# A change to a kernel

A Trainium2 kernel in raw Bass. Each change is traced through the code before it is run; then its result is given, and at the end why.

## The inputs

From the reference program:

~~~python
kernel_name = 'mk_flamingo_gated_d1_seqx_r4_c88f54'
~~~

The reference program's inputs, by name, type and shape:

~~~text
x: float32 [32, 112, 256]
ctx_1024: float32 [32, 375, 256]
g_xattn: float32 [1]
g_ffn: float32 [1]
L0_xattn_Wq: float32 [256, 256]
L0_xattn_bq: float32 [256]
L0_xattn_Wk: float32 [256, 256]
L0_xattn_bk: float32 [256]
L0_xattn_Wv: float32 [256, 256]
L0_xattn_bv: float32 [256]
L0_xattn_Wo: float32 [256, 256]
L0_xattn_bo: float32 [256]
L0_xattn_w1: float32 [64, 3]
L0_xattn_b1: float32 [64]
L0_xattn_w2: float32 [64, 64]
L0_xattn_b2: float32 [64]
L0_xattn_w3: float32 [1, 64]
L0_xattn_b3: float32 [1]
L0_ffn_w_gate: float32 [1024, 256]
L0_ffn_w_up: float32 [1024, 256]
L0_ffn_w_down: float32 [256, 1024]
~~~

## The kernel

This version passes the check below. Parts that the changes do not touch are left out, as marked.

~~~python
import math
from contextlib import ExitStack
import concourse.bass as bass
from concourse import mybir
F32 = mybir.dt.float32
BF16 = mybir.dt.bfloat16
ALU = mybir.AluOpType
ACT = mybir.ActivationFunctionType
AX = mybir.AxisListType
B, SQ, SK, D = 32, 112, 375, 256
H, DK = 16, 16
P = 128
C = D // P
HG = P // DK
KC = 3
KR = P
KEYS = [min(KR, SK - c * KR) for c in range(KC)]
SKP = KC * KR
VW = 32
F = 1024
FC = F // P
DH = 64
LOG_T_MIN, LOG_T_MAX = math.log(0.1), math.log(10.0)
EPS = 1e-5
ROUND = 1.5 * 2.0 ** 23
FLT_MAX = 3.4028234663852886e38
TWO_ONES = 1.0 + 0x3F80 / 2.0 ** 23
PARTS = 3
K_STACK = [0, 1, 2, 0, 1, 0]
STACK = len(K_STACK) * DK
MROW = STACK
SLOTS = 8
RING = 4
KRING = 6
CRING = 6
VRING = 3
SRING = 8
K_AHEAD = 2
Q_AHEAD = 2
V_LAG = 2
BACK = 26
O_LAG = 4
P_LAG = 5
LN_GROUPS = [(0, 1), (1, 4), (4, 10)]
HOMED = 4
LN2 = math.log(2.0)
TILES = B * SQ // P
GROUP = 2
EARLY_TILES = 22
EARLY_GROUPS = EARLY_TILES // GROUP
HRING, XRING = 3, 6
XSC_MIN = 1e-5 * math.sqrt(EPS)
GROUPS = TILES // GROUP
TAIL = SLOTS * B + 2
def gated_block(nc, x_d, ctx_d, cst, out_d):
    qbounce = nc.dram_tensor("qbounce", (KRING, PARTS, DK * H, SQ), BF16).ap()
    x2_d = nc.dram_tensor("x2_dram", (B, SQ, D), F32).ap()
    x2_rows = x2_d.rearrange("b s d -> (b s) d")
    out_rows = out_d.rearrange("b s d -> (b s) d")
    es = ExitStack()
    with es:
        def sb(name, shape, dt=F32):
            return es.enter_context(nc.sbuf_tensor(name, shape, dt))
        def ps(name, shape, dt=F32):
            return es.enter_context(nc.psum_tensor(name, shape, dt))
        def sem(name):
            return es.enter_context(nc.semaphore(name))
# ... lines 68 to 74 left out
        ident, identb = sb("ident_sb", [P, P]), sb("identb_sb", [P, P], BF16)
# ... lines 76 to 82 left out
        room = sb("kst", [P, KRING * H * SKP // 2])
        stacks = room.ap().bitcast(BF16).rearrange("p (i h k) -> p i h k", i=KRING, h=H)
        kst = [stacks[0:MROW + PARTS, i] for i in range(KRING)]
# ... lines 86 to 100 left out
        rl, on, onn, ong = sb("rl", [SQ, H]), sb("on", [SQ, D]), sb("onn", [SQ, D]), sb("ong", [SQ, D])
# ... lines 102 to 104 left out
        LN_REST = LN_GROUPS[-1][1]
        PAIRS = (B - LN_REST) // 2
        x_in_pt = pt[0:SQ, :, :, :].rearrange("s a c q -> s (a c q)")
        passing = [x2[:, :, :], xt[0:SQ, :, :], xm[:, :, :]]
        def x_row(b):
            return x_in_pt[:, b * D:(b + 1) * D]
        FW = D * F // P
        gf, tgf, tgd = sb("gf_sb", [P, 1]), sb("tgf", [P, 1]), sb("tgd", [P, 1])
        raw_in_va = vas[:, :, :, :, :].rearrange("p i c h v -> p (i c h v)")
        wraw = [pt[:, :, :, :].rearrange("p a c q -> p (a c q)")[:, 0:FW], raw_in_va[:, 0:FW], raw_in_va[:, FW:2 * FW]]
        wq8 = [sb(f"wq8_{i}", [P, FW], BF16) for i in range(3)]
# ... lines 116 to 121 left out
        hmax, hsc, hinv, ysc = sb("hmax", [P, TILES]), sb("hsc", [P, TILES]), sb("hinv", [P, TILES]), sb("ysc", [P, TILES])
# ... lines 123 to 127 left out
        room_at = [0]
        def roomy(ring, elements, bf16=False):
            first = room_at[0]
            each = elements // 2 if bf16 else elements
            room_at[0] = first + ring * each
            view = room.ap().bitcast(BF16) if bf16 else room.ap()
            scale = 2 if bf16 else 1
            return [view[:, scale * (first + i * each):scale * (first + (i + 1) * each)] for i in range(ring)]
        sg, hh, hr = roomy(2, F), roomy(2, F), roomy(HRING, F)
        hq, hqt = roomy(HRING, F, True), roomy(2, F, True)
        yo, xr = roomy(2, D), roomy(XRING, D)
        def need(k):
            return (P * k + P - 1) // SQ
        def xqt(k):
            slot = k % EARLY_TILES
            home, at = (in_kp, slot) if slot < 17 else (in_kf, slot - 17)
            return home[:, at * D:(at + 1) * D].rearrange("p (c r) -> p c r", c=C)
        p_s = [ps(f"p_s{i}", [P, 2, 512]) for i in range(2)]
        p_t = [ps(f"p_t{i}", [P, 512]) for i in range(2)]
        p_o = ps("p_o", [P, 512])
        p_m = ps("p_m", [P, 512])
        RIDE, RIDE_H, RIDE_G = SK, H // 4 * SQ, H // 4 * SQ + 2 * H
# ... lines 150 to 155 left out
        OT_AT, XT_AT = 2, 0
        V_AT = {6: (0, V_LAG), 7: (1, V_LAG), 0: (2, V_LAG + 1)}
        V_COPY_AT = {7: (0, V_LAG), 0: (1, V_LAG + 1), 1: (2, V_LAG + 1)}
        last_ride = p_t[1][:, 0:C * SQ].rearrange("p (c q) -> p c q", c=C)
        tail_ride = p_s[0][:, 1, 0:C * SQ].rearrange("p (c q) -> p c q", c=C)
        p_g, p_u = p_s[0], p_s[1]
        p_ht = p_t[0].ap().bitcast(BF16)
        p_y = [p_o, p_m]
        def st_home(r, i):
            return p_s[1][:, i, :] if r + BACK >= TAIL and r % 2 == 1 else p_t[i][:, :]
        def ride_of(t, m5):
            return last_ride if m5 == B - 1 else tail_ride if t >= TAIL else ride[t % 2]
        def p_xq(i):
            home = p_s[0].ap().bitcast(BF16).rearrange("p b k -> p (b k)") if i < EARLY_GROUPS else p_t[1].ap().bitcast(BF16)
            return home[:, 0:GROUP * D].rearrange("p (g c r) -> p g c r", g=GROUP, c=C)
# ... lines 171 to 197 left out
        s_gfl, s_abs, s_tot, s_tn, s_scl, s_wqx, s_fw = (sem(f"s_f_{i}") for i in (
            "gate_loaded", "abs_sums", "total", "totals_chain", "scaled", "levels_chain", "levels"))
        s_xl2 = [sem(f"s_f_stat_tile{i}") for i in range(2)]
        s_bn2, s_ln2, s_sq2 = sem("s_f_bn"), sem("s_f_ln"), sem("s_f_sqrt")
        s_gl = [sem(f"s_f_x_group{i}") for i in range(2)]
        s_ag, s_gx, s_gr, s_gk, s_gq, s_gt, s_gc, s_gs = (sem(f"s_f_x_{i}") for i in ("means", "chain", "rounded", "clipped", "quant", "transposed", "copied", "scales"))
        s_g, s_u, s_sg, s_h, s_hmx, s_hsc, s_hinv, s_hr, s_hcl, s_hq = (sem(f"s_f_{i}") for i in (
            "gated", "up", "silu", "h", "hmax", "hscale", "hinverse", "hround", "hclip", "hquant"))
        s_ht, s_htc, s_y, s_ysc, s_yo = (sem(f"s_f_{i}") for i in ("ht", "ht_copied", "down", "yscale", "y"))
        s_xr = [sem(f"s_f_residual{i}") for i in range(XRING)]
        s_out = [sem(f"s_f_out{i}") for i in range(2)]
        WEIGHTS = 11
        PRP_ONES, PRP_ROWS, PRP_LN2, PRP_VA = 1, 3, 4, 4 + VRING
        WQ, IDB, TGBO, W1B = 2, 3, 4, 7
        WRAW_AT, ABS_AT, TOT_AT, VA_AT = (6, 0, 3), (13, 7, 10), 14, 19
        SCALE_AT, LEVELS_AT, SCALED = (18, 15, 16), (21, 16, 18), (3, 1, 2)
        PAIR_AT, PAIR_BN, PAIR_AGGR, ROWS_AT = 2, 8, 9, 9
        TN_TOT, TN_SCALE, TN_TGD = 2, 3, 4
        LN_DONE = 4 * len(LN_GROUPS)
        LN_VPE, LN_ALL = LN_DONE + 1, LN_DONE + 2
        LN_AT, LN_SQRT_AT, LN_RSTD_AT = (None, -16, -6), (None, -13, -4), (None, None, -4)
        FIRST_STACK, X2_AT = -10, -8
        REST_VAR, REST_SQRT, REST_RSTD = PAIR_AT + 3 * PAIRS + 5, PAIR_AT + 3 * PAIRS + 6, PAIR_AT + 3 * PAIRS + 8
        def ln_group(x):
            return next(i for i, (first, end) in enumerate(LN_GROUPS) if first <= x < end)
        def pair_at(t, lag):
            j, off = divmod(t - PAIR_AT - lag, 3)
            return j if off == 0 and 0 <= j < PAIRS else None
        def count(per_batch, n, extra=0):
            return per_batch * n + extra
        def ring_count(per_use, n, ring):
            return per_use * (n // ring + 1)
        ORDER = ["V2", "Q", "K0", "OP", "K1", "OB", "V0", "V1"]
        OF = {"Q": Q_AHEAD, "V0": -V_LAG, "V1": -V_LAG, "V2": -V_LAG - 1, "OP": -P_LAG, "K0": K_AHEAD, "K1": K_AHEAD, "OB": -O_LAG}
        FIRST, FIRST_KEYS = 2, {-16: (0, 0), -14: (0, 1), -12: (1, 0), -10: (1, 1)}
        def k_home(f, c):
            return p_t[c] if f < FIRST else p_m
        def active(piece, n):
            return 0 <= n + OF[piece] < B
        def emptied(piece, n):
            b = n + OF[piece]
            return {
                "Q": (s_qc, count(1, b, 1)),
                "V0": (s_vc, count(3, b, 1)), "V1": (s_vc, count(3, b, 2)), "V2": (s_vc, count(3, b, 3)),
                "K0": (s_kc, count(2, b, 1)), "K1": (s_kc, count(2, b, 2)),
                "OB": (s_on, count(1, b, 1)), "OP": (s_x2, count(1, b, 1)),
            }[piece]
        def before(piece, n):
            at = ORDER.index(piece)
            while n >= -K_AHEAD:
                at -= 1
                if at < 0:
                    n, at = n - 1, SLOTS - 1
                if n >= -K_AHEAD and active(ORDER[at], n) and not (ORDER[at] in ("K0", "K1") and n + K_AHEAD < FIRST):
                    return emptied(ORDER[at], n)
            return None
        def pair_of(n):
            return n % 2 == 0 and 2 <= n <= B
        BETWEEN = {SLOTS * (B + 3) + 4: 0, SLOTS * (B + 3) + 6: 1, SLOTS * (B + 3) + 7: 2, SLOTS * (B + 4) + 1: 3, SLOTS * (B + 4) + 3: 4, SLOTS * (B + 4) + 5: 5, SLOTS * (B + 5) + 6: 6}
        X_AT, SQ_AT = TAIL, 7
        VAR_AT, SQRT_AT, RSTD_AT, RSTD_LATE = SLOTS * B + 6, SLOTS * B + 7, SLOTS * (B + 3) + 2, 18
        LATE_AT = {8: EARLY_GROUPS, 11: EARLY_GROUPS + 1, 14: EARLY_GROUPS + 2}
        def group_at(t, lag):
            i, odd = divmod(t - X_AT - lag, 2)
            return i if odd == 0 and 0 <= i < EARLY_GROUPS else None
        def timeline(slot, tile):
            for t in range(-SLOTS * K_AHEAD, SLOTS * (B + P_LAG + 1) + 7):
                slot(t)
                if t in BETWEEN:
                    tile(BETWEEN[t])
            for s in range(len(BETWEEN), TILES + 6):
                tile(s)
        block = es.enter_context(nc.Block())
        @block.sync
        def _(sp):
            def load_ctx(b):
                sp.dma_start(ctxt[:, b % CRING], ctx_d[b].rearrange("(c p) k -> p c k", p=P)).then_inc(s_ctx[b % CRING], 16)
            def load_xa(b):
                sp.dma_start(xa[:, b % 2, :], x_d[b]).then_inc(s_xa[b % 2], 16)
            def load_w(dst, name, done):
                sp.dma_start(dst[:, :, :], cst[name].rearrange("(c p) o -> p c o", p=P)).then_inc(done, 16)
            def load_x(i):
                first, end = LN_GROUPS[i]
                sp.dma_start(x_in_pt[:, first * D:end * D].rearrange("s (b d) -> s b d", d=D), x_d[first:end].rearrange("b s d -> s b d")).then_inc(s_xs[i], 16)
# ... lines 282 to 288 left out
            def load_pair(j):
                if j >= len(passing):
                    sp.wait_ge(s_pbn, count(1, j - len(passing), 1))
                b = LN_REST + 2 * j
                sp.dma_start(passing[j % len(passing)], x_d[b:b + 2].rearrange("b s d -> s b d")).then_inc(s_xp[j % len(passing)], 16)
            def stack_first():
                for i, part in sorted(enumerate(K_STACK), key=lambda s: s[1]):
                    if i == part:
                        sp.wait_ge(*((s_kx, 1), (s_kx, 3), (s_kp2, 1))[part])
                    if i == 1:
                        bounce_q(0)
                    dst = kst[0][i * DK:(i + 1) * DK].rearrange("d (h c) k -> d h c k", c=C)[:, :, 0, 0:SK]
                    sp.dma_start(dst, kp[:, 0, 0, part, :]).then_inc(s_kst[0], 16)
            def stack_k(f, c):
                sp.wait_ge(s_kp2, count(2, f, c + 1))
                for i, part in enumerate(K_STACK):
                    dst = kst[f % KRING][i * DK:(i + 1) * DK].rearrange("d (h c) k -> d h c k", c=C)[:, :, c, 0:SK]
                    sp.dma_start(dst, kp[:, f % 2, c, part, :]).then_inc(s_kst[f % KRING], 16)
            def bounce_q(f):
                sp.wait_ge(s_qp2, count(1, f, 1))
                sp.dma_start(qbounce[f % KRING].rearrange("r (p c) q -> p r (c q)", c=C),
                             qp[:, f % 2].rearrange("p r c q -> p r (c q)")).then_inc(s_qd, 16)
            def load_group(i):
                if i >= 2:
                    sp.wait_ge(s_gx, count(4, i - 2, 1))
                for g in range(GROUP):
                    k = GROUP * i + g
                    sp.dma_start(xl[:, i % 2, g, :], x2_rows[P * k:P * (k + 1)]).then_inc(s_gl[i % 2], 16)
            def slot(t):
# ... lines 318 to 371 left out
                if p == 6 and 0 <= b < B:
                    sp.wait_ge(s_x2d[b % 2], ring_count(16, b, 2))
                    for k in range(TILES):
                        if need(k) == b:
# ... lines 376 to 380 left out
                i = group_at(t, -3)
                if i is not None:
                    if i == 0:
                        sp.wait_ge(s_vmm, count(3, 27, 3))
                    load_group(i)
            def tile(s):
                n = s - 5
                if 0 <= n < TILES:
                    sp.wait_ge(s_yo, count(1, n, 1))
                    sp.dma_start(out_rows[P * n:P * (n + 1)], yo[n % 2]).then_inc(s_out[n % 2], 16)
                n = s
                if 0 <= n < TILES:
                    if n == 0:
                        sp.wait_ge(s_st, 2 * SLOTS * B)
                    if n >= XRING:
                        sp.wait_ge(s_yo, count(1, n - XRING, 1))
                    sp.dma_start(xr[n % XRING], x2_rows[P * n:P * (n + 1)]).then_inc(s_xr[n % XRING], 16)
                if s + 1 in LATE_AT:
                    load_group(LATE_AT[s + 1])
            timeline(slot, tile)
            for i in range(2):
                sp.wait_ge(s_out[i], 16 * (TILES // 2))
        @block.gpsimd
        def _(pool):
            nc.gpsimd.memset(ones, 1.0).then_inc(s_prp, 1)
            pool.wait_ge(s_prp, PRP_ONES)
            nc.gpsimd.memset(stacks[0:MROW + PARTS, :, :, SK:SKP].rearrange("p i h k -> p (i h) k"), 0.0).then_inc(s_prp, 1)
            pool.wait_ge(s_prp, PRP_ONES + 1)
# ... lines 409 to 412 left out
            def split_k(b, c):
# ... lines 414 to 416 left out
                if b >= 2:
                    pool.wait_ge(s_kst[(b - 2) % KRING], ring_count(192, b - 2, KRING))
                hi, mid, lo = (kp[:, b % 2, c, i] for i in range(PARTS))
                done = count(6, b, 3 * c) if b == 0 else count(6, b, 3 * c - 3)
                nc.gpsimd.tensor_scalar(hi, kf[:, c], 1.0, 0.0, ALU.mult, ALU.add).then_inc(s_kx, 1)
                pool.wait_ge(s_kx, done + 1)
                nc.gpsimd.tensor_tensor(kf[:, c], kf[:, c], hi, ALU.subtract).then_inc(s_kx, 1)
                pool.wait_ge(s_kx, done + 2)
                nc.gpsimd.tensor_scalar(mid, kf[:, c], 1.0, 0.0, ALU.mult, ALU.add).then_inc(s_kx, 1)
                pool.wait_ge(s_kx, done + 3)
                nc.gpsimd.tensor_tensor(lo, kf[:, c], mid, ALU.subtract).then_inc(s_kp2, 1)
            def split_q(b):
# ... lines 429 to 432 left out
                done = count(3, b)
                nc.gpsimd.tensor_scalar(hi, qf[:, :, :], 1.0, 0.0, ALU.mult, ALU.add).then_inc(s_qx, 1)
                pool.wait_ge(s_qx, done + 1)
                pool.wait_ge(s_qs, count(1, b, 1))
                nc.gpsimd.tensor_tensor(qf[:, :, :], qf[:, :, :], hi, ALU.subtract).then_inc(s_qx, 1)
                pool.wait_ge(s_qx, done + 2)
                nc.gpsimd.tensor_scalar(mid, qf[:, :, :], 1.0, 0.0, ALU.mult, ALU.add).then_inc(s_qx, 1)
                pool.wait_ge(s_qx, done + 3)
                nc.gpsimd.tensor_tensor(lo, qf[:, :, :], mid, ALU.subtract).then_inc(s_qp2, 1)
            odd, even = float(SK // 2), float(SK - SK // 2)
            def slot(t):
# ... lines 444 to 479 left out
                    def upto(i):
                        pool.wait_ge(s_fx, 9 * (j - 1) + i)
# ... lines 482 to 508 left out
                if (p == 5 and n >= 0 or t == X2_AT) and 1 < n + 3 < B:
# ... lines 510 to 512 left out
                    if x >= HOMED:
                        pool.wait_ge(s_xa[x % 2], ring_count(16, x - HOMED, 2))
                    nc.gpsimd.tensor_scalar(xn[:, :], xa[:, x % 2, :] if x >= HOMED else x_row(x), mv[:, x, 0:1], rstd[:, x:x + 1], ALU.subtract, ALU.mult).then_inc(s_xn, 1)
                if p == 4 and 0 <= n + K_AHEAD < B:
                    split_k(n + K_AHEAD, 0)
                if p == 7 and 0 <= m < B:
                    pool.wait_ge(s_on, count(1, m, 1))
                    nc.gpsimd.tensor_scalar(onn[:, :], on[:, :], 0.0, -FLT_MAX, ALU.min, ALU.max).then_inc(s_onx, 1)
                    nc.gpsimd.tensor_scalar(on[:, :], on[:, :], FLT_MAX, 0.0, ALU.min, ALU.max).then_inc(s_onx, 1)
                    if m > 0:
                        pool.wait_ge(s_ott, count(1, m))
                    pool.wait_ge(s_onx, count(2, m, 2))
                    nc.gpsimd.tensor_tensor(ong[:, :], onn[:, :], on[:, :], ALU.add).then_inc(s_ong, 1)
                for i in range(3):
                    if t == LEVELS_AT[i]:
                        pool.wait_ge(s_scl, SCALED[i])
                        nc.gpsimd.tensor_scalar(wraw[i], wraw[i], ROUND + 1.0, ROUND - 1.0, ALU.min, ALU.max).then_inc(s_wqx, 1)
                    if t == LEVELS_AT[i] + 1:
                        pool.wait_ge(s_wqx, SCALED[i])
                        nc.gpsimd.tensor_scalar(wq8[i][:, :], wraw[i], 1.0, -ROUND, ALU.mult, ALU.add).then_inc(s_fw, 1)
                if t == VA_AT:
                    pool.wait_ge(s_fw, 2)
# ... lines 535 to 540 left out
            def quant_group(i):
                pool.wait_ge(s_gr, count(1, i, 1))
                if i == 0:
                    pool.wait_ge(s_qd, 16 * B)
                nc.gpsimd.tensor_scalar(fxn[:, i % 2], fxn[:, i % 2], ROUND + 127.0, ROUND - 128.0, ALU.min, ALU.max).then_inc(s_gk, 1)
                pool.wait_ge(s_gk, count(1, i, 1))
                if i >= 2:
                    pool.wait_ge(s_gt, count(1, i - 2, 1))
                nc.gpsimd.tensor_scalar(fxq[:, i % 2], fxn[:, i % 2], 1.0, -ROUND, ALU.mult, ALU.add).then_inc(s_gq, 1)
            def tile(s):
                n = s - 1
                if 0 <= n < TILES:
                    pool.wait_ge(s_hsc, count(1, n, 1))
                    if n == 0:
                        pool.wait_ge(s_tn, TN_TGD)
                    nc.gpsimd.tensor_tensor(ysc[:, n:n + 1], tgd[:, :], hsc[:, n:n + 1], ALU.mult).then_inc(s_ysc, 1)
                    pool.wait_ge(s_hr, count(1, n, 1))
                    if n >= HRING:
                        pool.wait_ge(s_ht, count(1, n - HRING, 1))
                    nc.gpsimd.tensor_scalar(hr[n % HRING], hr[n % HRING], ROUND + 127.0, ROUND - 128.0, ALU.min, ALU.max).then_inc(s_hcl, 1)
                    pool.wait_ge(s_hcl, count(1, n, 1))
                    nc.gpsimd.tensor_scalar(hq[n % HRING], hr[n % HRING], 1.0, -ROUND, ALU.mult, ALU.add).then_inc(s_hq, 1)
                if s - 2 in LATE_AT:
                    quant_group(LATE_AT[s - 2])
            timeline(slot, tile)
        @block.vector
        def _(dve):
            steps = [0]
            def chain(ins, done, at):
                steps[0] += 1
                ins.then_inc(done, 1)
                dve.wait_ge(done, at)
            def ln_stats(i):
                first, end = LN_GROUPS[i]
                dve.wait_ge(s_xs[i], 16)
                for b in range(first, end):
                    last = nc.vector.bn_stats(st1[:, b], x_row(b))
                chain(last, s_ln, count(4, i, 1))
                for b in range(first, end):
                    last = nc.vector.bn_aggr(mv[:, b], st1[:, b])
                chain(last, s_ln, count(4, i, 2))
                chain(nc.vector.tensor_scalar(vpe[0:SQ, first:end], mv[:, first:end, 1], EPS, None, ALU.add), s_ln, count(4, i, 3))
            def ln_rstd(i):
                first, end = LN_GROUPS[i]
                dve.wait_ge(s_lnq, i + 1)
                chain(nc.vector.reciprocal(rstd[:, first:end], sdev[0:SQ, first:end]), s_ln, count(4, i, 4))
# ... lines 587 to 592 left out
            def split_first_q():
                lo, mid, hi = (qp[:, 0, i] for i in range(PARTS))
                chain(nc.vector.tensor_copy(hi, qf[:, :, :]), s_qx, 1)
                dve.wait_ge(s_qs, 1)
                chain(nc.vector.tensor_tensor(qf[:, :, :], qf[:, :, :], hi, ALU.subtract), s_qx, 2)
                chain(nc.vector.tensor_copy(mid, qf[:, :, :]), s_qx, 3)
                nc.vector.tensor_tensor(lo, qf[:, :, :], mid, ALU.subtract).then_inc(s_qp2, 1)
            def split_first_k():
                hi, mid, lo = (kp[:, 0, 1, i] for i in range(PARTS))
                dve.wait_ge(s_kc, 2)
                chain(nc.vector.tensor_copy(hi, kf[:, 1]), s_kd, 1)
                chain(nc.vector.tensor_tensor(kf[:, 1], kf[:, 1], hi, ALU.subtract), s_kd, 2)
                chain(nc.vector.tensor_copy(mid, kf[:, 1]), s_kd, 3)
                dve.wait_ge(s_kp2, 1)
                nc.vector.tensor_tensor(lo, kf[:, 1], mid, ALU.subtract).then_inc(s_kp2, 1)
# ... lines 608 to 651 left out
                def copy_v(b, ch):
                    if ch == 0 and b == 0:
                        dve.wait_ge(s_prp, PRP_VA)
                    if ch == 0 and b >= VRING:
                        dve.wait_ge(s_pv, count(4, b - VRING, 4))
                    dve.wait_ge(s_vmm, count(3, b, ch + 1))
                    nc.vector.tensor_tensor(va[b % VRING][0:KEYS[ch], ch, :, 0:DK], p_m[0:KEYS[ch], 0:D].rearrange("k (h d) -> k h d", d=DK),
                                            bv[0:KEYS[ch], :].rearrange("k (h d) -> k h d", d=DK), ALU.add).then_inc(s_vc, 1)
# ... lines 660 to 745 left out
            def rows_var(first, end, j):
                dve.wait_ge(s_ag, end)
                nc.vector.tensor_scalar(vpe2[:, first:end], mv2[:, first:end, 1], EPS, None, ALU.add).then_inc(s_ln2, 1)
            def rows_scale(first, end, j):
                dve.wait_ge(s_sq2, j + 1)
                nc.vector.reciprocal(rstd2[:, first:end], sdev2[:, first:end]).then_inc(s_ln2, 1)
                dve.wait_ge(s_ln2, count(3, j, 2))
                dve.wait_ge(s_gx, count(4, end // GROUP))
                nc.vector.tensor_tensor(rstd2[:, first:end], rstd2[:, first:end], xsc[:, first:end], ALU.mult).then_inc(s_ln2, 1)
                dve.wait_ge(s_ln2, count(3, j, 3))
                nc.vector.tensor_scalar(gsc[:, first:end], rstd2[:, first:end], wtot[:, 0:1], None, ALU.mult).then_inc(s_gs, 1)
                nc.vector.tensor_scalar(usc[:, first:end], rstd2[:, first:end], wtot[:, 1:2], None, ALU.mult).then_inc(s_gs, 1)
            def x_group(i):
                of = slice(GROUP * i, GROUP * (i + 1))
                dve.wait_ge(s_gl[i % 2], ring_count(16 * GROUP, i, 2))
                dve.wait_ge(s_ag, GROUP * (i + 1))
                if i == 0:
                    dve.wait_ge(s_bn, SLOTS * B)
                if i >= 2:
                    dve.wait_ge(s_gq, count(1, i - 2, 1))
                for g in range(GROUP):
                    k = GROUP * i + g
                    last = nc.vector.tensor_scalar(fxn[:, i % 2, g], xl[:, i % 2, g], mv2[:, k, 0:1], None, ALU.subtract)
                last.then_inc(s_gx, 1)
                dve.wait_ge(s_gx, count(4, i, 1))
                nc.vector.tensor_reduce(xmax[:, of], fxn[:, i % 2], axis=AX.X, op=ALU.max, apply_absolute_value=True).then_inc(s_gx, 1)
                dve.wait_ge(s_gx, count(4, i, 2))
                nc.vector.tensor_scalar(xsc[:, of], xmax[:, of], XSC_MIN, 1.0 / 127.0, ALU.max, ALU.mult).then_inc(s_gx, 1)
                dve.wait_ge(s_gx, count(4, i, 3))
                nc.vector.reciprocal(xinv[:, of], xsc[:, of]).then_inc(s_gx, 1)
            def copy_group(i):
                dve.wait_ge(s_gt, count(1, i, 1))
                if i == 0:
                    dve.wait_ge(s_kp2, count(2, B - 1, 2))
                    for b in (B - 2, B - 1):
                        dve.wait_ge(s_kst[b % KRING], ring_count(192, b, KRING))
                for g in range(GROUP):
                    k = GROUP * i + g
                    if k >= EARLY_TILES:
                        dve.wait_ge(s_u, count(1, k - EARLY_TILES, 1))
                    last = nc.vector.tensor_copy(xqt(k), p_xq(i)[:, g])
                last.then_inc(s_gc, 1)
            def tile(s):
                if s == SQ_AT:
                    rows_var(EARLY_TILES, TILES, 1)
                if s == RSTD_LATE:
                    rows_scale(EARLY_TILES, TILES, 1)
                if s - 4 in LATE_AT:
                    copy_group(LATE_AT[s - 4])
                n = s - 5
                if 0 <= n < TILES:
                    dve.wait_ge(s_y, count(1, n, 1))
                    dve.wait_ge(s_ysc, count(1, n, 1))
                    dve.wait_ge(s_xr[n % XRING], ring_count(16, n, XRING))
                    if n >= 2:
                        dve.wait_ge(s_out[n % 2], ring_count(16, n - 2, 2))
                    nc.vector.scalar_tensor_tensor(out=yo[n % 2], in0=p_y[n % 2][:, 0:D], scalar=ysc[:, n:n + 1],
                                                   in1=xr[n % XRING], op0=ALU.mult, op1=ALU.add).then_inc(s_yo, 1)
                n = s
                if 0 <= n < TILES:
                    dve.wait_ge(s_sg, count(1, n, 1))
                    dve.wait_ge(s_u, count(1, n, 1))
                    dve.wait_ge(s_gs, 4 if n >= EARLY_TILES else 2)
                    if n >= 2:
                        dve.wait_ge(s_hr, count(1, n - 2, 1))
                    nc.vector.scalar_tensor_tensor(out=hh[n % 2].rearrange("p (b k) -> p b k", b=2), in0=p_u[:, :, :], scalar=usc[:, n:n + 1],
                                                   in1=sg[n % 2].rearrange("p (b k) -> p b k", b=2), op0=ALU.mult, op1=ALU.mult).then_inc(s_h, 1)
                    dve.wait_ge(s_h, count(1, n, 1))
                    nc.vector.tensor_reduce(hmax[:, n:n + 1], hh[n % 2], axis=AX.X, op=ALU.max, apply_absolute_value=True).then_inc(s_hmx, 1)
                    dve.wait_ge(s_hmx, count(1, n, 1))
                    nc.vector.tensor_scalar(hsc[:, n:n + 1], hmax[:, n:n + 1], 1e-5, 1.0 / 127.0, ALU.max, ALU.mult).then_inc(s_hsc, 1)
                    dve.wait_ge(s_hsc, count(1, n, 1))
                    nc.vector.reciprocal(hinv[:, n:n + 1], hsc[:, n:n + 1]).then_inc(s_hinv, 1)
                if s in LATE_AT:
                    x_group(LATE_AT[s])
            timeline(slot, tile)
        @block.scalar
        def _(act):
            def load_w(dst, name, done):
                act.dma_start(dst[:, :, :], cst[name].rearrange("(c p) o -> p c o", p=P)).then_inc(done, 16)
            def load(dst, name, done):
                act.dma_start(dst[:, :], cst[name]).then_inc(done, 16)
            def root(first, end):
                nc.scalar.activation(sdev[0:SQ, first:end], vpe[0:SQ, first:end], ACT.Sqrt).then_inc(s_lnq, 1)
            def stack_first():
                act.wait_ge(s_prp, PRP_ONES + 1)
                for i, part in sorted(enumerate(K_STACK), key=lambda s: s[1]):
                    if i == part:
                        act.wait_ge(*((s_kd, 1), (s_kd, 3), (s_kp2, 2))[part])
                    dst = kst[0][i * DK:(i + 1) * DK].rearrange("d (h c) k -> d h c k", c=C)[:, :, 1, 0:SK]
                    act.dma_start(dst, kp[:, 0, 1, part, :]).then_inc(s_kst[0], 16)
# ... lines 837 to 844 left out
            def slot(t):
# ... lines 846 to 866 left out
                def copy_k():
                    c = (p - 3) // 2
                    if f == 0 and c == 0:
                        act.wait_ge(s_bk, 16)
                    act.wait_ge(s_kmm, count(2, f, c + 1))
                    if f > 0:
                        act.wait_ge(s_kp2, count(2, f - 1, c + 1))
                    nc.scalar.activation(kf[:, c], k_home(f, c)[:, 0:SK], ACT.Identity, bias=bk[:, c:c + 1],
                                         accum_out=sumk[:, f % SRING, c:c + 1]).then_inc(s_kc, 1)
# ... lines 876 to 916 left out
                if 0 <= r < SLOTS * B:
# ... lines 918 to 920 left out
                    for i in range(2):
# ... lines 922 to 927 left out
                        nc.scalar.activation(pt[:, (2 * r + i) % 8], st_home(r, i)[:, 0:KC * SQ].rearrange("k (c q) -> k c q", c=KC), ACT.Exp,
                                             scale=ct[:, nr % RING, h:h + 1]).then_inc(s_e2, 1)
                if 0 <= t - 1 < SLOTS * B:
                    ne, pe_ = divmod(t - 1, SLOTS)
# ... lines 932 to 941 left out
                for i in range(3):
                    if t == ABS_AT[i]:
                        act.wait_ge(s_wl[i], 16)
                        nc.scalar.activation(wq8[i][:, :], wraw[i], ACT.Abs, accum_out=wsum[:, i:i + 1]).then_inc(s_abs, 1)
                    if t == SCALE_AT[i]:
                        act.wait_ge(s_tn, TN_SCALE)
                        nc.scalar.activation(wraw[i], wraw[i], ACT.Copy, scale=wscale[:, i:i + 1], bias=ROUND).then_inc(s_scl, 1)
                if p == 6 and pair_of(n):
                    act.wait_ge(s_h1, n // 2)
                    if n == 2:
                        act.wait_ge(s_w, 16 * WEIGHTS)
                    if n > 2:
                        act.wait_ge(s_h2, n // 2 - 1)
                    nc.scalar.activation(hid1[:, :], t_h1, ACT.Gelu, bias=b1[:, 0:1]).then_inc(s_g1, 1)
                i = group_at(t, 1)
                if i is not None:
                    round_group(i)
            def round_group(i):
                act.wait_ge(s_gx, count(4, i, 4))
                for g in range(GROUP):
                    k = GROUP * i + g
                    last = nc.scalar.activation(fxn[:, i % 2, g], fxn[:, i % 2, g], ACT.Copy, scale=xinv[:, k:k + 1], bias=ROUND)
                last.then_inc(s_gr, 1)
            def tile(s):
                n = s
                if 0 <= n < TILES:
                    act.wait_ge(s_g, count(1, n, 1))
                    act.wait_ge(s_gs, 4 if n >= EARLY_TILES else 2)
                    if n >= 2:
                        act.wait_ge(s_h, count(1, n - 2, 1))
                    nc.scalar.activation(sg[n % 2].rearrange("p (b k) -> p b k", b=2), p_g[:, :, :], ACT.Silu, scale=gsc[:, n:n + 1]).then_inc(s_sg, 1)
                n = s - 1
                if 0 <= n < TILES:
                    act.wait_ge(s_hinv, count(1, n, 1))
                    if n >= HRING:
                        act.wait_ge(s_hq, count(1, n - HRING, 1))
                    nc.scalar.activation(hr[n % HRING], hh[n % 2], ACT.Copy, scale=hinv[:, n:n + 1], bias=ROUND).then_inc(s_hr, 1)
                n = s - 3
                if 0 <= n < TILES:
                    act.wait_ge(s_ht, count(1, n, 1))
                    if n >= 2:
                        act.wait_ge(s_y, count(1, n - 2, 1))
                    nc.scalar.copy(hqt[n % 2], p_ht).then_inc(s_htc, 1)
                if s - 1 in LATE_AT:
                    round_group(LATE_AT[s - 1])
                if s == SQ_AT:
                    act.wait_ge(s_ln2, 4)
                    nc.scalar.activation(sdev2[:, EARLY_TILES:TILES], vpe2[:, EARLY_TILES:TILES], ACT.Sqrt).then_inc(s_sq2, 1)
            timeline(slot, tile)
        @block.tensor
        def _(pe):
# ... lines 993 to 995 left out
            def take(piece, n):
                free = before(piece, n)
                if free is not None:
                    pe.wait_ge(*free)
            def first_key(f, c):
                if f == 0 and c == 0:
                    pe.wait_ge(s_wk, 16)
                if c == 0:
                    pe.wait_ge(s_ctx[f], 16)
                if f > 0:
                    pe.wait_ge(s_kc, count(2, f - 1, c + 1))
                for k in range(C):
                    last = nc.tensor.matmul(p_t[c][:, 0:SK], wk[:, k, c * P:(c + 1) * P], ctxt[:, f, k, :], start=(k == 0), stop=(k == C - 1))
                last.then_inc(s_kmm, 1)
            def slot(t):
# ... lines 1011 to 1013 left out
                if t >= 2:
                    pe.wait_ge(s_e1, min(t - 1, SLOTS * B))
                if p == OT_AT and 0 <= m5 < B:
                    pe.wait_ge(s_ong, count(1, m5, 1))
# ... lines 1018 to 1153 left out
                if p == 7 and pair_of(n):
                    pe.wait_ge(s_g2, n // 2)
                    mm(t_h3, w3b[:, :], hid2[:, :], start=True, stop=True).then_inc(s_h3, 1)
                if t == TOT_AT:
                    pe.wait_ge(s_abs, 3)
                    pe.wait_ge(s_prp, PRP_ONES)
                    mm(p_t[0][:, 0:3], ones, wsum[:, :], start=True, stop=True).then_inc(s_tot, 1)
                i = group_at(t, 3)
                if i is not None:
# ... lines 1163 to 1165 left out
            def transpose_group(i):
                pe.wait_ge(s_gq, count(1, i, 1))
                if i > 0:
                    pe.wait_ge(s_gc, count(1, i))
                for g in range(GROUP):
                    for c in range(C):
                        last = nc.tensor.transpose(p_xq(i)[:, g, c, :], fxq[:, i % 2, g, c * P:(c + 1) * P], identb[:, :])
                last.then_inc(s_gt, 1)
            def product(dst, wm, n):
                for hf in range(2):
                    for k in range(C):
                        last = nc.tensor.matmul(dst[:, hf, :], xqt(n)[:, k, :], wq8[wm][:, k * F + hf * 512:k * F + (hf + 1) * 512],
                                                start=(k == 0), stop=(k == C - 1))
                return last
            def tile(s):
                n = s
                if 0 <= n < TILES:
                    pe.wait_ge(s_gc, count(1, n // GROUP, 1))
                    if n == 0:
                        pe.wait_ge(s_gc, EARLY_GROUPS)
                        pe.wait_ge(s_otc, B - 1)
                        pe.wait_ge(s_fw, 3)
                    else:
                        pe.wait_ge(s_sg, count(1, n))
                    product(p_g, 0, n).then_inc(s_g, 1)
                n = s - 3
                if 0 <= n < TILES:
                    pe.wait_ge(s_hq, count(1, n, 1))
                    if n > 0:
                        pe.wait_ge(s_htc, count(1, n))
                    for c in range(FC):
                        last = nc.tensor.transpose(p_ht[:, c * P:(c + 1) * P], hq[n % HRING][:, c * P:(c + 1) * P], identb[:, :])
                    last.then_inc(s_ht, 1)
                n = s
                if 0 <= n < TILES:
                    if n == 0:
                        pe.wait_ge(s_e2, 2 * SLOTS * B)
                    else:
                        pe.wait_ge(s_h, count(1, n))
                    product(p_u, 1, n).then_inc(s_u, 1)
                n = s - 4
                if 0 <= n < TILES:
                    pe.wait_ge(s_htc, count(1, n, 1))
                    if n == 0:
                        pe.wait_ge(s_oc, B)
                    elif n == 1:
                        pe.wait_ge(s_x2, B)
                    else:
                        pe.wait_ge(s_yo, count(1, n - 2, 1))
                    for k in range(FC):
                        last = nc.tensor.matmul(p_y[n % 2][:, 0:D], hqt[n % 2][:, k * P:(k + 1) * P], wq8[2][:, k * D:(k + 1) * D], start=(k == 0), stop=(k == FC - 1))
                    last.then_inc(s_y, 1)
                if s - 3 in LATE_AT:
                    if LATE_AT[s - 3] == EARLY_GROUPS:
                        pe.wait_ge(s_otc, B)
                    transpose_group(LATE_AT[s - 3])
            timeline(slot, tile)
def kernel(x, ctx_1024, g_xattn, g_ffn, L0_xattn_Wq, L0_xattn_bq, L0_xattn_Wk, L0_xattn_bk, L0_xattn_Wv, L0_xattn_bv,
# ... lines 1224 to 1228 left out
    def rows(a, n=P):
        a = np.asarray(a).reshape(-1)
        return np.broadcast_to(a, (n, a.size))
    def by_tile(w):
        w = np.asarray(w)
        return w.reshape(HG, C, DK, -1).transpose(1, 2, 0, 3).reshape(D, -1)
    arrays = {
# ... lines 1236 to 1245 left out
        "ident": np.eye(P, dtype=np.float32), "hmask": np.tile(np.eye(HG, dtype=np.float32), (DK, 1)),
# ... lines 1247 to 1249 left out
    aps = {k[:-5]: nc.dram_tensor(k, a.shape, mybir.dt.from_np(a.dtype), kind="ExternalInput").ap() for k, a in arrays.items()}
    out = nc.dram_tensor("out_dram", (B, SQ, D), F32, kind="ExternalOutput").ap()
# ... lines 1252 to 1254 left out
~~~

## The check

Each version is built for the chip and then run in the instruction-level simulator with its race detector on. The run must end, and the outputs must be finite and agree with the reference within bounds. A version can fail by a data race, a semaphore race, a deadlock, NaN or inf, wrong values, a read of memory that it has not written, or a refusal by the build. The simulator fills memory that was never written with NaN and refuses most reads of bytes that still belong to an earlier tile.

## Change 1, to the kernel above

~~~diff
--- before.py
+++ after.py
@@ -48,7 +48,8 @@
 GROUP = 2
 EARLY_TILES = 22
 EARLY_GROUPS = EARLY_TILES // GROUP
-HRING, XRING = 3, 6
+HRING, XRING, T_LAG, Y_LAG, YRING = 4, 8, 2, 5, 4
+ON_DVE = 2
 XSC_MIN = 1e-5 * math.sqrt(EPS)
 GROUPS = TILES // GROUP
 TAIL = SLOTS * B + 2
@@ -134,8 +135,10 @@
             scale = 2 if bf16 else 1
             return [view[:, scale * (first + i * each):scale * (first + (i + 1) * each)] for i in range(ring)]
         sg, hh, hr = roomy(2, F), roomy(2, F), roomy(HRING, F)
-        hq, hqt = roomy(HRING, F, True), roomy(2, F, True)
-        yo, xr = roomy(2, D), roomy(XRING, D)
+        hq, hqt = roomy(HRING, F, True), roomy(HRING, F, True)
+        ty, yo, xr = roomy(2, D), roomy(YRING, D), roomy(XRING, D)
+        def halves(n):
+            return [slice(0, F // 2), slice(F // 2, F)] if n == TILES - 1 else [slice(0, F)]
         def need(k):
             return (P * k + P - 1) // SQ
         def xqt(k):
@@ -159,7 +162,6 @@
         last_ride = p_t[1][:, 0:C * SQ].rearrange("p (c q) -> p c q", c=C)
         tail_ride = p_s[0][:, 1, 0:C * SQ].rearrange("p (c q) -> p c q", c=C)
         p_g, p_u = p_s[0], p_s[1]
-        p_ht = p_t[0].ap().bitcast(BF16)
         p_y = [p_o, p_m]
         def st_home(r, i):
             return p_s[1][:, i, :] if r + BACK >= TAIL and r % 2 == 1 else p_t[i][:, :]
@@ -203,9 +205,11 @@
         s_ag, s_gx, s_gr, s_gk, s_gq, s_gt, s_gc, s_gs = (sem(f"s_f_x_{i}") for i in ("means", "chain", "rounded", "clipped", "quant", "transposed", "copied", "scales"))
         s_g, s_u, s_sg, s_h, s_hmx, s_hsc, s_hinv, s_hr, s_hcl, s_hq = (sem(f"s_f_{i}") for i in (
             "gated", "up", "silu", "h", "hmax", "hscale", "hinverse", "hround", "hclip", "hquant"))
-        s_ht, s_htc, s_y, s_ysc, s_yo = (sem(f"s_f_{i}") for i in ("ht", "ht_copied", "down", "yscale", "y"))
+        s_ht = [sem(f"s_f_ht{i}") for i in range(HRING)]
+        s_hd = sem("s_f_last_clip")
+        s_y, s_ysc, s_yc, s_yo = (sem(f"s_f_{i}") for i in ("down", "yscale", "y_scaled", "y"))
         s_xr = [sem(f"s_f_residual{i}") for i in range(XRING)]
-        s_out = [sem(f"s_f_out{i}") for i in range(2)]
+        s_out = [sem(f"s_f_out{i}") for i in range(YRING)]
         WEIGHTS = 11
         PRP_ONES, PRP_ROWS, PRP_LN2, PRP_VA = 1, 3, 4, 4 + VRING
         WQ, IDB, TGBO, W1B = 2, 3, 4, 7
@@ -265,7 +269,7 @@
                 slot(t)
                 if t in BETWEEN:
                     tile(BETWEEN[t])
-            for s in range(len(BETWEEN), TILES + 6):
+            for s in range(len(BETWEEN), TILES + Y_LAG + 3):
                 tile(s)
         block = es.enter_context(nc.Block())
         @block.sync
@@ -384,10 +388,16 @@
                         sp.wait_ge(s_vmm, count(3, 27, 3))
                     load_group(i)
             def tile(s):
-                n = s - 5
+                n = s - T_LAG
+                if 0 <= n < TILES:
+                    sp.wait_ge(s_hq, count(1, n, len(halves(n))))
+                    if n >= HRING:
+                        sp.wait_ge(s_y, count(1, n - HRING, 1))
+                    sp.dma_start_transpose(hqt[n % HRING].rearrange("p (k r) -> p k r", k=FC), hq[n % HRING]).then_inc(s_ht[n % HRING], 16)
+                n = s - Y_LAG - 2
                 if 0 <= n < TILES:
                     sp.wait_ge(s_yo, count(1, n, 1))
-                    sp.dma_start(out_rows[P * n:P * (n + 1)], yo[n % 2]).then_inc(s_out[n % 2], 16)
+                    sp.dma_start(out_rows[P * n:P * (n + 1)], yo[n % YRING]).then_inc(s_out[n % YRING], 16)
                 n = s
                 if 0 <= n < TILES:
                     if n == 0:
@@ -398,8 +408,8 @@
                 if s + 1 in LATE_AT:
                     load_group(LATE_AT[s + 1])
             timeline(slot, tile)
-            for i in range(2):
-                sp.wait_ge(s_out[i], 16 * (TILES // 2))
+            for i in range(YRING):
+                sp.wait_ge(s_out[i], 16 * (TILES // YRING))
         @block.gpsimd
         def _(pool):
             nc.gpsimd.memset(ones, 1.0).then_inc(s_prp, 1)
@@ -550,16 +560,20 @@
             def tile(s):
                 n = s - 1
                 if 0 <= n < TILES:
-                    pool.wait_ge(s_hsc, count(1, n, 1))
-                    if n == 0:
-                        pool.wait_ge(s_tn, TN_TGD)
-                    nc.gpsimd.tensor_tensor(ysc[:, n:n + 1], tgd[:, :], hsc[:, n:n + 1], ALU.mult).then_inc(s_ysc, 1)
                     pool.wait_ge(s_hr, count(1, n, 1))
                     if n >= HRING:
-                        pool.wait_ge(s_ht, count(1, n - HRING, 1))
-                    nc.gpsimd.tensor_scalar(hr[n % HRING], hr[n % HRING], ROUND + 127.0, ROUND - 128.0, ALU.min, ALU.max).then_inc(s_hcl, 1)
+                        pool.wait_ge(s_ht[n % HRING], ring_count(16, n - HRING, HRING))
+                    half = halves(n)[0]
+                    nc.gpsimd.tensor_scalar(hr[n % HRING][:, half], hr[n % HRING][:, half], ROUND + 127.0, ROUND - 128.0, ALU.min, ALU.max).then_inc(s_hcl, 1)
                     pool.wait_ge(s_hcl, count(1, n, 1))
-                    nc.gpsimd.tensor_scalar(hq[n % HRING], hr[n % HRING], 1.0, -ROUND, ALU.mult, ALU.add).then_inc(s_hq, 1)
+                    nc.gpsimd.tensor_scalar(hq[n % HRING][:, half], hr[n % HRING][:, half], 1.0, -ROUND, ALU.mult, ALU.add).then_inc(s_hq, 1)
+                n = s - Y_LAG - 1
+                if 0 <= n < TILES - ON_DVE:
+                    pool.wait_ge(s_yc, count(1, n, 1))
+                    pool.wait_ge(s_xr[n % XRING], ring_count(16, n, XRING))
+                    if n >= YRING:
+                        pool.wait_ge(s_out[n % YRING], ring_count(16, n - YRING, YRING))
+                    nc.gpsimd.tensor_tensor(yo[n % YRING], ty[n % 2], xr[n % XRING], ALU.add).then_inc(s_yo, 1)
                 if s - 2 in LATE_AT:
                     quant_group(LATE_AT[s - 2])
             timeline(slot, tile)
@@ -792,15 +806,6 @@
                     rows_scale(EARLY_TILES, TILES, 1)
                 if s - 4 in LATE_AT:
                     copy_group(LATE_AT[s - 4])
-                n = s - 5
-                if 0 <= n < TILES:
-                    dve.wait_ge(s_y, count(1, n, 1))
-                    dve.wait_ge(s_ysc, count(1, n, 1))
-                    dve.wait_ge(s_xr[n % XRING], ring_count(16, n, XRING))
-                    if n >= 2:
-                        dve.wait_ge(s_out[n % 2], ring_count(16, n - 2, 2))
-                    nc.vector.scalar_tensor_tensor(out=yo[n % 2], in0=p_y[n % 2][:, 0:D], scalar=ysc[:, n:n + 1],
-                                                   in1=xr[n % XRING], op0=ALU.mult, op1=ALU.add).then_inc(s_yo, 1)
                 n = s
                 if 0 <= n < TILES:
                     dve.wait_ge(s_sg, count(1, n, 1))
@@ -818,6 +823,23 @@
                     nc.vector.reciprocal(hinv[:, n:n + 1], hsc[:, n:n + 1]).then_inc(s_hinv, 1)
                 if s in LATE_AT:
                     x_group(LATE_AT[s])
+                n = s - 1
+                if n == TILES - 1:
+                    half = halves(n)[1]
+                    dve.wait_ge(s_hr, count(1, n, 2))
+                    nc.vector.tensor_scalar(hr[n % HRING][:, half], hr[n % HRING][:, half], ROUND + 127.0, ROUND - 128.0, ALU.min, ALU.max).then_inc(s_hd, 1)
+                    dve.wait_ge(s_hd, 1)
+                    dve.wait_ge(s_ht[n % HRING], ring_count(16, n - HRING, HRING))
+                    nc.vector.tensor_scalar(hq[n % HRING][:, half], hr[n % HRING][:, half], 1.0, -ROUND, ALU.mult, ALU.add).then_inc(s_hq, 1)
+                n = s - Y_LAG - 1
+                if TILES - ON_DVE <= n < TILES:
+                    dve.wait_ge(s_y, count(1, n, 1))
+                    dve.wait_ge(s_ysc, count(1, n, 1))
+                    dve.wait_ge(s_xr[n % XRING], ring_count(16, n, XRING))
+                    dve.wait_ge(s_out[n % YRING], ring_count(16, n - YRING, YRING))
+                    dve.wait_ge(s_yo, count(1, n))
+                    nc.vector.scalar_tensor_tensor(out=yo[n % YRING], in0=p_y[n % 2][:, 0:D], scalar=ysc[:, n:n + 1],
+                                                   in1=xr[n % XRING], op0=ALU.mult, op1=ALU.add).then_inc(s_yo, 1)
             timeline(slot, tile)
         @block.scalar
         def _(act):
@@ -963,6 +985,13 @@
                     last = nc.scalar.activation(fxn[:, i % 2, g], fxn[:, i % 2, g], ACT.Copy, scale=xinv[:, k:k + 1], bias=ROUND)
                 last.then_inc(s_gr, 1)
             def tile(s):
+                n = s - Y_LAG - 1
+                if 0 <= n < TILES - ON_DVE:
+                    act.wait_ge(s_y, count(1, n, 1))
+                    act.wait_ge(s_ysc, count(1, n, 1))
+                    if n >= 2:
+                        act.wait_ge(s_yo, count(1, n - 2, 1))
+                    nc.scalar.activation(ty[n % 2], p_y[n % 2][:, 0:D], ACT.Copy, scale=ysc[:, n:n + 1]).then_inc(s_yc, 1)
                 n = s
                 if 0 <= n < TILES:
                     act.wait_ge(s_g, count(1, n, 1))
@@ -975,13 +1004,11 @@
                     act.wait_ge(s_hinv, count(1, n, 1))
                     if n >= HRING:
                         act.wait_ge(s_hq, count(1, n - HRING, 1))
-                    nc.scalar.activation(hr[n % HRING], hh[n % 2], ACT.Copy, scale=hinv[:, n:n + 1], bias=ROUND).then_inc(s_hr, 1)
-                n = s - 3
-                if 0 <= n < TILES:
-                    act.wait_ge(s_ht, count(1, n, 1))
-                    if n >= 2:
-                        act.wait_ge(s_y, count(1, n - 2, 1))
-                    nc.scalar.copy(hqt[n % 2], p_ht).then_inc(s_htc, 1)
+                    for half in halves(n):
+                        nc.scalar.activation(hr[n % HRING][:, half], hh[n % 2][:, half], ACT.Copy, scale=hinv[:, n:n + 1], bias=ROUND).then_inc(s_hr, 1)
+                    if n == 0:
+                        act.wait_ge(s_tn, TN_TGD)
+                    nc.scalar.activation(ysc[:, n:n + 1], hsc[:, n:n + 1], ACT.Copy, scale=tgd[:, 0:1]).then_inc(s_ysc, 1)
                 if s - 1 in LATE_AT:
                     round_group(LATE_AT[s - 1])
                 if s == SQ_AT:
@@ -1188,14 +1215,6 @@
                     else:
                         pe.wait_ge(s_sg, count(1, n))
                     product(p_g, 0, n).then_inc(s_g, 1)
-                n = s - 3
-                if 0 <= n < TILES:
-                    pe.wait_ge(s_hq, count(1, n, 1))
-                    if n > 0:
-                        pe.wait_ge(s_htc, count(1, n))
-                    for c in range(FC):
-                        last = nc.tensor.transpose(p_ht[:, c * P:(c + 1) * P], hq[n % HRING][:, c * P:(c + 1) * P], identb[:, :])
-                    last.then_inc(s_ht, 1)
                 n = s
                 if 0 <= n < TILES:
                     if n == 0:
@@ -1203,17 +1222,17 @@
                     else:
                         pe.wait_ge(s_h, count(1, n))
                     product(p_u, 1, n).then_inc(s_u, 1)
-                n = s - 4
+                n = s - Y_LAG
                 if 0 <= n < TILES:
-                    pe.wait_ge(s_htc, count(1, n, 1))
+                    pe.wait_ge(s_ht[n % HRING], ring_count(16, n, HRING))
                     if n == 0:
                         pe.wait_ge(s_oc, B)
                     elif n == 1:
                         pe.wait_ge(s_x2, B)
                     else:
-                        pe.wait_ge(s_yo, count(1, n - 2, 1))
+                        pe.wait_ge(s_yc, count(1, n - 2, 1))
                     for k in range(FC):
-                        last = nc.tensor.matmul(p_y[n % 2][:, 0:D], hqt[n % 2][:, k * P:(k + 1) * P], wq8[2][:, k * D:(k + 1) * D], start=(k == 0), stop=(k == FC - 1))
+                        last = nc.tensor.matmul(p_y[n % 2][:, 0:D], hqt[n % HRING][:, k * P:(k + 1) * P], wq8[2][:, k * D:(k + 1) * D], start=(k == 0), stop=(k == FC - 1))
                     last.then_inc(s_y, 1)
                 if s - 3 in LATE_AT:
                     if LATE_AT[s - 3] == EARLY_GROUPS:
~~~

### Trace

1. The diff, hunk by hunk.
- Constants: HRING 3→4, XRING 6→8, new T_LAG=2, Y_LAG=5, YRING=4, ON_DVE=2.
- `roomy`: `hqt` gets HRING slots, new `ty` (2), `yo` YRING; `halves(n)` splits tile 27 only.
- `p_ht` removed.
- Semaphores: `s_ht` one per slot, `s_hd`, `s_yc`, `s_out` four; `s_htc` gone.
- `timeline`: s runs to TILES+7 = 35.
- SP: `dma_start_transpose` hq→hqt at n=s-2; store at n=s-7; final waits.
- Pool: `ysc` removed; clip and quant on `halves(n)[0]`; new `yo = ty + xr` at n=s-6 for n<26.
- DVE: old `yo` removed; second half of tile 27; `yo` for n=26, 27.
- ACT: `ty` from `p_y`; `hr` in halves; `ysc`; `hqt` copy removed.
- PE: `p_ht` transposes removed; down matmul at n=s-5, waits `s_ht`, `s_yc`.

2. Space in `room`. TILES = 32·112/128 = 28. `room` holds 6·16·384/2 = 18432 floats per partition. Views: sg 2048, hh 2048, hr 4096, hq 2048, hqt 2048, ty 512, yo 1024, xr 2048, total 15872. They fit. SP's first transpose into `room` follows `s_st >= 2*SLOTS*B` at tile 0. Seven semaphores are added net.

3. The DMA transpose. It is issued from SP, bf16, destination SBUF, 128 partitions. `hqt` starts at float 10240, byte 40960, slots 2048 bytes apart, so 32-byte aligned. That meets the constraints in the Trainium skill, "DMA: Bandwidth & Descriptors". No other transposing stream appears in the printed lines; SP's `slot` is partly left out. How a [128,1024] source maps onto the [128,8,128] destination, the Trainium skill does not say.
- Read of `hq`: waits `s_hq >= n+1`; for n=27, 27+2 = 29. Increments: 27 by pool, plus one half each from pool and DVE, 29. No wait asks for 28, the value either half could supply.
- Overwrite of `hqt[n%4]`: `s_y >= n-3`, PE finished tile n-4.
- Overwrite of `hq[n%4]` by pool: n=4 waits `s_ht[0] >= 16`; n=27 waits `s_ht[3] >= 16·(23//4+1) = 96`, transposes 3, 7, …, 23. Transpose n needs `s_hq >= n+1`, so it cannot fill the count early.
- PE: n=27 waits `s_ht[3] >= 112`, seven transposes. Counts agree.

4. Halves of tile 27. `s_hr`: tiles 0..26 give 27, halves give 28 and 29, both from ACT. Pool waits 28 and touches columns 0:512; DVE waits 29 and touches 512:1024, chained by `s_hd >= 1`, with the same `s_ht[3] >= 96` before writing `hq`. The ranges are disjoint. ACT's `s_hq >= 24` frees `hr[3]`. This part is ordered.

5. `ysc` on ACT. It reads `hsc[:, n]` after `s_hinv >= n+1`; DVE issues that reciprocal behind `dve.wait_ge(s_hsc, count(1, n, 1))`, so `hsc` is written. `tgd` is covered by `s_tn >= TN_TGD` at n=0. The reader on the same engine waits `s_ysc >= n+1`. A [P,1] pointer scale with Copy is a legal operand.

6. `ty` and `yo` for n<26. ACT waits `s_y >= n+1`, and `s_yo >= n-1` frees `ty[n%2]`. Pool waits `s_yc >= n+1`, `s_xr`, and `s_out` for tile n-4; both its inputs are SBUF. PE overwrites `p_y[n%2]` after `s_yc >= n-1`; n=27 asks 26, and ACT supplies 26 (n=0..25). DVE's n=26 waits `s_yo >= 26`, n=27 waits 27, so `s_yo` counts in tile order. Stores n=0..27 fall at s=7..34; each `s_out[i]` reaches 7·16 = 112. PE writing `p_y[1]` (n=27) beside DVE reading `p_y[0]` uses another bank.

7. Is there a cycle among the tiles? SP at step s needs pool s-1, PE s-1, pool s-1 (`s_yo` of s-7; DVE s-1 for tiles 26 and 27), pool s-2 (residual, n-8), and for tile 27's `hq` DVE s-1 too. PE at s needs SP s-3, ACT s-1, DVE s-1 and, in `transpose_group` at s=11, 14, 17, pool s-1. ACT at s needs PE s-1 and s, pool s-2, DVE s-1. Pool at s needs ACT s, SP s-3. DVE at s needs PE s, ACT s, in `x_group` at s=8, 11, 14 SP s-1, and in its new blocks SP s-3 and pool s-1. All point backward or along PE→ACT→DVE/pool, except that ACT's tile(7) waits `s_ln2 >= 4` from the start of DVE's tile(7). No cycle among tiles. Between slots 284 and 302, tile(5) on PE waits `s_oc >= B` as tile(4) did before, and n=1 moves to tile(6) at slot 302. ACT and pool tile(6) need only PE's tile(5). The slot bodies are partly left out.

8. Waits removed with the PE transposes. `transpose_group` for groups 11..13 writes `p_xq`, the first 1024 bytes of `p_t[1]`, at s=11, 14, 17, behind `s_gq`, `s_gc`, `s_otc`; none was among the removed waits. `p_t[0]` has no tile user any more. `xqt` reuse keeps `s_u >= k-21`.

9. `p_y` first use. n=0 writes `p_o` after `s_oc >= B`, n=1 writes `p_m` after `s_x2 >= B`. Unchanged and still in front of the matmul.

10. New views in `room` against `kst` readers. Early writes: `sg` from ACT behind `s_g`; `xr` behind `s_st >= 512`. Layout moved: `hr` now covers floats 4096..8191, `hq` 8192.., `ty` 12288..12799, `yo` 12800..13823, `xr` 13824..15871. Each `kst` slot is 3072 floats; batches 30, 31 use slots 0, 1, batch 29 slot 5 (15360 on). Tile 0 comes at slot 284, after the 256 score slots. PE's `product(p_u…)` at n=0 waits `s_e2 >= 512`, the last exp of the transposed scores, so `hh`, `hr`, `hq`, `hqt`, `ty`, `yo` all follow it through `s_u`, `s_h`, `s_hinv`, `s_hr`, `s_hq`, `s_y`. `xr` slots 6 and 7 are issued by SP after its wait on `s_st`. The old readers are done.

11. Reuse of `hh`. DVE overwrites `hh[n%2]` after `s_hr >= n-1`; the highest n-2 is 25, below the split tile. `hsc` and `hinv` have a column per tile. On ACT, `ysc` follows the `hr` activation and shares no bytes with it.

12. Reuse of `xr[n%8]`: SP waits `s_yo >= n-7`, the reader of tile n-8, always pool since n-8 ≤ 19. Reader n=27 waits `s_xr[3] >= 64`: loads 3, 11, 19, 27. Agreed. DVE n=26 waits `s_out[2] >= 96`, stores 2..22, and store 26 depends on it.

13. Values. `ty = p_y·ysc`, then `+ xr`, both fp32: the old expression in two roundings. Tile 27's clip uses the same constants on both engines. `hqt[p,k,r] = hq[r, k·128+p]` is the layout the matmul slice needs, provided the DMA transposes per 128-column block.

14. Weighing. No race, count mismatch or cycle appears in the printed lines. The riskiest new access is the transpose reading `hq[3]` of tile 27 from two writers, closed by `sp.wait_ge(s_hq, count(1, n, len(halves(n))))` = 29. The open risk is the builder's handling of the 3-D SBUF-to-SBUF transpose, which would show as a refusal or wrong values. The forecast is a pass.

Verdict before the run: it passes the check (chance of passing: 69 in 100).

### Result

The version failed with a data race.

~~~text
RaceCondition: Single-core race (core 0)
WRITE(kst) without proper synchronization with prior op READ(kst) that updates s_f_ht2 to 112, but this WRITE only waited on s_f_ht2 >= 96. The prior op is SDMA packets on HWDGE queue of SP (qSPDynamicHW) engines 0,1,2,3,4,5,6,7,8,9,10,11,12,13,14,15 (#816 on engine 0).
Prior Instruction I-1349 :  SP DmaTransposeAnt wait:S[s_f_down]>=23 out=[dt.bfloat16@kst_set+22528:[[36864, 128], [128, 8], [1, 128]]] in=[dt.bfloat16@kst_set+18432:[[36864, 128], [1, 1024]]] tile_src_rows=16 tile_src_cols=128  update:S[s_f_ht2]+=16
Current Instruction I-3628 :  PL TensorScalarPtr wait:S[s_f_hclip]>=27 out=[dt.bfloat16@kst_set+18432:[[36864, 128], [1, 1024]]] in=[dt.float32@kst_set+6144:[[18432, 128], [1, 1024]], 1, -12582912] op0=AluOpType.mult reverse0=False op1=AluOpType.add reverse1=False apply_transpose=False is_tensor_scalar_addr=False is_scalar_tensor_tensor=False is_tensor_tensor_scan=False negate_second_output=False  update:S[s_f_hquant]++1
~~~

## Trying a fix

Both instructions belong to tile 26. The prior one is SP's transpose reading `hq[2]`: its `s_f_down>=23` is n-3, and it raises `s_f_ht2` to 112. The current one is pool's write of the same `hq[2]`, waiting `s_f_hclip>=27`; its `s_f_ht2 >= 96` covers transposes 2 to 22. The read is thus not behind the write that should feed it. SP asks `s_hq >= 27`, meant as pool's tiles 0 to 26. The change's DVE half of tile 27 also increments `s_hq`, behind only `s_hr >= 29`, `s_hd` and `s_ht[3] >= 96`. Pool's 26 plus DVE's one make 27. The DVE increment can be made to follow pool's tile 26. One DVE wait supplies that and leaves the halves parallel. `s_yo`, also shared, already has such a wait.

~~~diff
--- before.py
+++ after.py
@@ -830,4 +830,5 @@
                     nc.vector.tensor_scalar(hr[n % HRING][:, half], hr[n % HRING][:, half], ROUND + 127.0, ROUND - 128.0, ALU.min, ALU.max).then_inc(s_hd, 1)
                     dve.wait_ge(s_hd, 1)
+                    dve.wait_ge(s_hq, count(1, n))
                     dve.wait_ge(s_ht[n % HRING], ring_count(16, n - HRING, HRING))
                     nc.vector.tensor_scalar(hq[n % HRING][:, half], hr[n % HRING][:, half], 1.0, -ROUND, ALU.mult, ALU.add).then_inc(s_hq, 1)
~~~

DVE now waits `s_hq >= 27`, which pool alone can supply, so its own increment is 28 or 29. SP's wait for 27 then counts only pool's tiles 0 to 26, and the wait for 29 counts everything. Pool's tile 26 needs `s_hr >= 27` and transpose 22, neither of which needs the blocked DVE step, so no cycle appears. What remains is a value or end-of-run fault that the race hid, such as the block layout of the transpose; a pass is likelier. Chance of passing: 85 in 100.

The patched version passed the check.

The pass confirms the added `dve.wait_ge(s_hq, count(1, n))` and values within bounds; the patched version was not run on a chip. It is a cure: DVE's increment now follows pool's 27th. It gives up one overlap, DVE's quantisation of its half of tile 27 beside pool's of tile 26; the two halves of tile 27 may still overlap. No run tested a hunk of the change alone.

## Why change 1 failed

Where every increment adds 1, as on `s_hq`, a counted wait identifies its producers only if every increment that it did not mean to count is ordered after those it counted, or after the wait. The rule follows from how `wait_ge` and `then_inc` count. Before the change, pool alone raised `s_hq`, one tile at a time. A chip meeting the same order would transpose tile 22's leftover or partly rewritten values and give wrong rows for tile 26 (not run).

The trace in hindsight. Step 3 went wrong: "No wait asks for 28, the value either half could supply." It assumed that DVE's increment follows pool's 27th. DVE's `s_hr >= 29` comes from ACT, which at s=28 waits on pool's counters only for `s_hq >= 24` and `s_yo >= 21`. Pool gives the latter at s=26, before it starts tile 26. The same step's "Transpose n needs `s_hq >= n+1`, so it cannot fill the count early" rests on that assumption for tile 26. Its conclusion still holds: SP issues transpose 26 behind `s_y >= 23`, which PE gives only after transpose 22 has brought `s_ht[2]` to 96. But pool's wait for 96 is met by transpose 22 and does not put pool's write of tile 26 after transpose 26, or before it.

Step 4's "This part is ordered" checked the two halves against each other and the reuse of their slot, but not DVE's increment of `s_hq` against pool's tile 26. Step 14 examined the wait for 29, which is sound, and skipped the wait for 27. Step 2's "Seven semaphores are added net" is a miscount: three for `s_ht`, two for `s_out`, two for `s_xr`, `s_hd` and `s_yc`, minus `s_htc`, make eight. Step 7's "ACT and pool tile(6) need only PE's tile(5)" holds only for the new `ty` and `yo` blocks: ACT's Silu at s=6 also waits `s_g >= 7`, which PE gives in its tile(6).

To carry over. When a change lets a second engine increment a counting semaphore, find the earliest count at which that increment can land, and test every wait from that value up, not only the final total.
